# Layer-1 and layer-2 projection `u` computed with the weights stationary, then transposed on TensorE, with buffers and semaphores rearranged to match

A Trainium2 kernel in raw Bass, reviewed for correctness before it was run.

## The reference

~~~python
import numpy as np
import jax
import jax.numpy as jnp
def _softmax(x, axis=-1):
    return jax.nn.softmax(x, axis=axis)
def _gelu(x):
    return jax.nn.gelu(x, approximate=True)
def _silu(x):
    return jax.nn.silu(x)
def _sigmoid(x):
    return jax.nn.sigmoid(x)
def _layernorm(x, axis=-1, eps=1e-05):
    m = jnp.mean(x, axis=axis, keepdims=True)
    v = jnp.var(x, axis=axis, keepdims=True)
    return (x - m) / jnp.sqrt(v + eps)
def _scatter_add(tgt, idx, src, axis=0):
    return tgt.at[idx].add(src)
def _segment_sum(src, seg, n):
    return jax.ops.segment_sum(src, seg, n)
kernel_name = 'mk_dlrm_tower_d1_rec_r8_805dca'
def setup_inputs(seed: int=0):
    np.random.seed(seed)
    _w = jnp.asarray
    def _rec_inputs():
        import jax
        import jax.numpy as jnp
        _tk = jax.random.key(seed)
        dense_ctx = jax.random.normal(jax.random.fold_in(_tk, 190), (2048, 16), jnp.float32)
        ids = jnp.stack([jax.random.randint(jax.random.fold_in(_tk, 200 + f), (2048,), 0, v, jnp.int32) for f, v in enumerate([1000, 1000, 1250, 12500, 1000, 1250, 1250, 1000, 1000, 12500, 1000, 1000, 12500, 12500, 12500, 1000])], axis=1)
        tbl_0 = 0.05 * jax.random.normal(jax.random.fold_in(_tk, 500 + 0), (1000, 256), jnp.float32)
        tbl_1 = 0.05 * jax.random.normal(jax.random.fold_in(_tk, 500 + 1), (1000, 256), jnp.float32)
        tbl_2 = 0.05 * jax.random.normal(jax.random.fold_in(_tk, 500 + 2), (1250, 256), jnp.float32)
        tbl_3 = 0.05 * jax.random.normal(jax.random.fold_in(_tk, 500 + 3), (12500, 256), jnp.float32)
        tbl_4 = 0.05 * jax.random.normal(jax.random.fold_in(_tk, 500 + 4), (1000, 256), jnp.float32)
        tbl_5 = 0.05 * jax.random.normal(jax.random.fold_in(_tk, 500 + 5), (1250, 256), jnp.float32)
        tbl_6 = 0.05 * jax.random.normal(jax.random.fold_in(_tk, 500 + 6), (1250, 256), jnp.float32)
        tbl_7 = 0.05 * jax.random.normal(jax.random.fold_in(_tk, 500 + 7), (1000, 256), jnp.float32)
        tbl_8 = 0.05 * jax.random.normal(jax.random.fold_in(_tk, 500 + 8), (1000, 256), jnp.float32)
        tbl_9 = 0.05 * jax.random.normal(jax.random.fold_in(_tk, 500 + 9), (12500, 256), jnp.float32)
        tbl_10 = 0.05 * jax.random.normal(jax.random.fold_in(_tk, 500 + 10), (1000, 256), jnp.float32)
        tbl_11 = 0.05 * jax.random.normal(jax.random.fold_in(_tk, 500 + 11), (1000, 256), jnp.float32)
        tbl_12 = 0.05 * jax.random.normal(jax.random.fold_in(_tk, 500 + 12), (12500, 256), jnp.float32)
        tbl_13 = 0.05 * jax.random.normal(jax.random.fold_in(_tk, 500 + 13), (12500, 256), jnp.float32)
        tbl_14 = 0.05 * jax.random.normal(jax.random.fold_in(_tk, 500 + 14), (12500, 256), jnp.float32)
        tbl_15 = 0.05 * jax.random.normal(jax.random.fold_in(_tk, 500 + 15), (1000, 256), jnp.float32)
        _rk = jax.random.fold_in(_tk, 7)
        W_top1 = 0.125 * jax.random.normal(jax.random.fold_in(_tk, 801), (64, 512), jnp.float32)
        W_top2 = 0.0441942 * jax.random.normal(jax.random.fold_in(_tk, 802), (512, 256), jnp.float32)
        W_top3 = 0.0625 * jax.random.normal(jax.random.fold_in(_tk, 803), (256, 1), jnp.float32)
        b_top1 = jnp.zeros((512,), jnp.float32)
        b_top2 = jnp.zeros((256,), jnp.float32)
        return (dense_ctx, ids, tbl_0, tbl_1, tbl_2, tbl_3, tbl_4, tbl_5, tbl_6, tbl_7, tbl_8, tbl_9, tbl_10, tbl_11, tbl_12, tbl_13, tbl_14, tbl_15, W_top1, b_top1, W_top2, b_top2, W_top3)
    dense_ctx, ids, tbl_0, tbl_1, tbl_2, tbl_3, tbl_4, tbl_5, tbl_6, tbl_7, tbl_8, tbl_9, tbl_10, tbl_11, tbl_12, tbl_13, tbl_14, tbl_15, W_top1, b_top1, W_top2, b_top2, W_top3 = _rec_inputs()
    def _L0_rec_setup():
        import jax, jax.numpy as jnp
        import numpy as np
        B, F, E = (512, 16, 256)
        N_LAYERS = 3
        key = jax.random.key(seed)
        k1, k2, k3 = jax.random.split(key, 3)
        x = jax.random.normal(k1, (B, F, E), dtype=jnp.float32)
        Ws = jax.random.normal(k2, (N_LAYERS, F, F * F), dtype=jnp.float32) * 0.05
        bs = jax.random.normal(k3, (N_LAYERS, F), dtype=jnp.float32) * 0.05
        return {'x': x, 'Ws': Ws, 'bs': bs}
    _L0_rec_all = _L0_rec_setup()
    _L0_rec_in = {k: v for k, v in _L0_rec_all.items() if k in ('Ws', 'bs')}
    del _L0_rec_all
    return {'dense_ctx': dense_ctx, 'ids': ids, 'tbl_0': tbl_0, 'tbl_1': tbl_1, 'tbl_2': tbl_2, 'tbl_3': tbl_3, 'tbl_4': tbl_4, 'tbl_5': tbl_5, 'tbl_6': tbl_6, 'tbl_7': tbl_7, 'tbl_8': tbl_8, 'tbl_9': tbl_9, 'tbl_10': tbl_10, 'tbl_11': tbl_11, 'tbl_12': tbl_12, 'tbl_13': tbl_13, 'tbl_14': tbl_14, 'tbl_15': tbl_15, 'W_top1': W_top1, 'b_top1': b_top1, 'W_top2': W_top2, 'b_top2': b_top2, 'W_top3': W_top3, 'L0_rec_Ws': _L0_rec_in['Ws'], 'L0_rec_bs': _L0_rec_in['bs']}
def reference(dense_ctx, ids, tbl_0, tbl_1, tbl_2, tbl_3, tbl_4, tbl_5, tbl_6, tbl_7, tbl_8, tbl_9, tbl_10, tbl_11, tbl_12, tbl_13, tbl_14, tbl_15, W_top1, b_top1, W_top2, b_top2, W_top3, L0_rec_Ws, L0_rec_bs):
    import jax
    import jax.numpy as jnp
    def _L0_rec_ref(x, Ws, bs):
        import jax, jax.numpy as jnp
        import numpy as np
        B, F, E = (512, 16, 256)
        N_LAYERS = 3
        B_, F_, E_ = x.shape
        n_layers = Ws.shape[0]
        xk = x
        outs = []
        for i in range(n_layers):
            z = jnp.einsum('bfe,bge->bfge', x, xk).reshape(B_, F_ * F_, E_)
            z = jnp.swapaxes(z, 1, 2)
            z = jnp.einsum('bcl,oc->bol', z, Ws[i]) + bs[i][None, :, None]
            z = jax.nn.relu(z)
            z = jnp.sum(z, axis=-1)
            outs.append(z)
            xk = jnp.broadcast_to(z[:, :, None], (B_, F_, E_))
        return jnp.concatenate(outs, axis=1)
    e = jnp.stack([tbl_0[ids[:, 0]], tbl_1[ids[:, 1]], tbl_2[ids[:, 2]], tbl_3[ids[:, 3]], tbl_4[ids[:, 4]], tbl_5[ids[:, 5]], tbl_6[ids[:, 6]], tbl_7[ids[:, 7]], tbl_8[ids[:, 8]], tbl_9[ids[:, 9]], tbl_10[ids[:, 10]], tbl_11[ids[:, 11]], tbl_12[ids[:, 12]], tbl_13[ids[:, 13]], tbl_14[ids[:, 14]], tbl_15[ids[:, 15]]], axis=1)
    z = _L0_rec_ref(e, L0_rec_Ws, L0_rec_bs)
    z = z.reshape(z.shape[0], -1)
    h = jnp.concatenate([z, dense_ctx], axis=1)
    h = jnp.maximum(h @ W_top1 + b_top1, 0.0)
    h = jnp.maximum(h @ W_top2 + b_top2, 0.0)
    y = h @ W_top3
    return y
_drawn_inputs = setup_inputs
def setup_inputs(seed=0):
    import zlib
    import numpy as np
    out = dict(_drawn_inputs(seed))
    spreads = {'b_top1': (0.0, 2.0), 'b_top2': (0.0, 2.0)}
    factors = {'dense_ctx': 8.0}
    for name, (base, spread) in spreads.items():
        noise = np.random.default_rng([zlib.crc32(name.encode()), seed]).standard_normal(out[name].shape)
        drawn = base * np.exp(spread * noise) if base else spread * noise
        out[name] = jnp.asarray(drawn.astype(out[name].dtype))
    for name, factor in factors.items():
        out[name] = (out[name] * factor).astype(out[name].dtype)
    return out
~~~

## The kernel before

This version passed the check below.

~~~python
import concourse.bass as bass
from concourse import mybir
from contextlib import ExitStack
B, F, E, L, O = 2048, 16, 256, 3, 16
DENSE, H1, H2 = 16, 512, 256
P = 128
NB = B // P
NC = E // P
COLS = F * P
BANK = 512
FPB = BANK // P
NJ = COLS // BANK
TILE = P // NJ
FF = F * F
ROUNDS = [("dve", 1), ("act", 0), ("dve", 2), ("dve", 3), ("pool", 7), ("dve", 4), ("pool", 8), ("dve", 5),
          ("dve", 6)]
NR = len(ROUNDS)
DVE_ROUNDS = [r for r, (who, _) in enumerate(ROUNDS) if who == "dve"]
POOL_ROUNDS = [r for r, (who, _) in enumerate(ROUNDS) if who == "pool"]
SHARED = len(DVE_ROUNDS) - 1
DVE_RING = 3
BANKS = 3
NG = COLS * NC // BANK
HIN = L * O + DENSE
NQ = 4
FIRST_LOOP, LOOP_END, PERIODS = 2, (NB - 1) // 2, NB // 2
LAST = NB - 1
PLAN = dict(vector=(0, 1, "zsum", 2, "z0", "layer 2", 3, "layer 1", 4, 5),
            evacuations=(0, 0, 2, 2, 2, 2, 0, 0, 0),
            squares=(0, 0, 0, 0, 0, 0, 1, 1, 2),
            layer2=(0, 0, 0, 5, 5, 4, 2, 0, 0),
            layer1=(0, 0, 0, 0, 0, 0, 2, 4, 4),
            late=(3, 3, 0, 0, 0, 0, 0, 0, 0),
            u=3,
            outer=(3, 2))
LAST_PLAN = dict(vector=(0, 1, "zsum", 2, "z0", "layer 1", 3, "layer 2", 4, 5),
                 evacuations=(0,) * NR, squares=(0,) * NR,
                 layer2=(0, 0, 0, 0, 0, 0, 6, 5, 5),
                 layer1=(0, 0, 0, 4, 6, 6, 0, 0, 0),
                 late=PLAN["late"],
                 u=6,
                 outer=(3, 2))
SCALAR_G = (4, 4)
CHUNKS = (4, 4, 4, 2, 2)
NJOBS = 8
TOP_JOBS = {LAST - 1: (1, 1, 0, 0, 0, 0, 2, 1, 0), LAST: (0, 0, 0, 1, 1, 2, 1, 1, 1)}
EARLY_JOBS = 2
SCALAR_O = (8, 8)
POOL_O = 3
DRAIN = (("top", 1), ("old", 4), ("top", 1), ("old", 3), ("top", 1), ("layer 1", 8), ("top", 2), ("old", 3),
         ("top", 1), ("old", 3), ("top", 1), ("old", 3), ("top", 1), ("layer 2", 8))
def tower(nc, tables, ids, dense, w0, wu, bias0, bias12, identity, pick, w_top1, w_top2, w_top3, b_top1,
          b_top2, out):
    f32, i32, u32 = mybir.dt.float32, mybir.dt.int32, mybir.dt.uint32
    ALU = mybir.AluOpType
    ACT = mybir.ActivationFunctionType
    AX = mybir.AxisListType
    ds = bass.ds
    ctx = ExitStack()
    with ctx:
        def sb(name, shape, dt=f32):
            return ctx.enter_context(nc.sbuf_tensor(name, shape, dt))
        def sem(name):
            return ctx.enter_context(nc.semaphore(name))
        gathered = sb("gathered", [P, 2, F, E])
        xt = sb("xt", [P, 2, NC, COLS])
        squares = sb("squares", [P, NC, COLS])
        dve_prods = sb("dve_prods", [P, DVE_RING, NC, COLS])
        pool_prods = sb("pool_prods", [P, NC, COLS + COLS // 2])
        relus = sb("relus", [P, BANKS, BANK])
        u_sb = sb("u_sb", [P, 2, F * 2 * O])
        outer = sb("outer", [P, 2, O * FF])
        zsum = sb("zsum", [P, P])
        z0 = sb("z0", [P, 2, O])
        z1 = sb("z1", [P, 2, O])
        z2 = sb("z2", [P, 2, O])
        h_all = sb("h_all", [P, NB, HIN])
        idx_all = sb("idx_all", [P, NB * F], i32)
        idx = sb("idx", [P, 2, F], i32)
        w0_sb = sb("w0_sb", [P, NC, TILE])
        wu_sb = sb("wu_sb", [P, NC, 2 * O])
        bias0_sb = sb("bias0_sb", [P, 1])
        bias0x2 = sb("bias0x2", [P, 1])
        bias12_sb = sb("bias12_sb", [P, 2 * O])
        ident = sb("ident", [P, P])
        pick_sb = sb("pick_sb", [P, TILE])
        h2 = sb("h2", [P, 2, BANK])
        y = sb("y", [1, BANK])
        wt3 = sb("wt3", [P, 2])
        bt1 = sb("bt1", [P, 4])
        bt2 = sb("bt2", [P, 2])
        zero = sb("zero", [P, 1])
        wt1 = gathered[:, 0, 0:2, :].rearrange("p a b -> p (a b)")
        wt2 = gathered[:, 0, 2:6, :].rearrange("p k n -> p (k n)")
        h_in = gathered[:, 0, 6:8, :].rearrange("p a b -> p (a b)")
        h1 = gathered[:, 0, 8:16, :].rearrange("p (m a) b -> p m (a b)", m=4)
        old_outer = squares[:].rearrange("p c n -> p (c n)")
        ps = [ctx.enter_context(nc.psum_tensor(f"ps{i}", [P, BANK], f32)) for i in range(8)]
        ps_round, ps_tr, ps_sum, ps_u = ps[0:BANKS], ps[3:5], ps[5:7], ps[7]
        idx_loaded = sem("idx_loaded")
        idx_ready = sem("idx_ready")
        idx_copied = sem("idx_copied")
        rows_loaded = [sem("rows_loaded0"), sem("rows_loaded1")]
        first_rows_loaded = [sem(f"first_rows_loaded{i}") for i in range(NJ)]
        consts_loaded = sem("consts_loaded")
        bias_ready = sem("bias_ready")
        tr_done = sem("tr_done")
        xt_ready = sem("xt_ready")
        squares_ready = sem("squares_ready")
        dve_prods_ready = sem("dve_prods_ready")
        pool_prods_ready = sem("pool_prods_ready")
        round_done = sem("round_done")
        relu_ready = sem("relu_ready")
        sum_done = sem("sum_done")
        zsum_ready = sem("zsum_ready")
        zt_done = sem("zt_done")
        z0_ready = sem("z0_ready")
        u_done = sem("u_done")
        u_ready = sem("u_ready")
        outer_ready = [sem("outer1_ready"), sem("outer2_ready")]
        layer_done = [sem("layer1_done"), sem("layer2_done")]
        scalar_outer_ready = [sem("scalar_outer1_ready"), sem("scalar_outer2_ready")]
        old_outer_ready = sem("old_outer_ready")
        pool_outer_ready = sem("pool_outer_ready")
        vector_layer_done = sem("vector_layer_done")
        kept = sem("kept")
        dense_loaded = sem("dense_loaded")
        top_zeroed = sem("top_zeroed")
        top_loaded = sem("top_loaded")
        top_done = sem("top_done")
        top_ready = sem("top_ready")
        stored = sem("stored")
        block = ctx.enter_context(nc.Block())
        NCONST, NTOP = 7, 5
        def periods(eng, step):
            for k in range(FIRST_LOOP):
                for s in range(2):
                    step(k, s)
            with eng.Fori(FIRST_LOOP, LOOP_END) as k:
                for s in range(2):
                    step(k, s)
            for k in range(LOOP_END, PERIODS):
                for s in range(2):
                    step(k, s)
        def plan(k, s):
            return LAST_PLAN if isinstance(k, int) and 2 * k + s == LAST else PLAN
        def top_jobs(k, s, r):
            if not isinstance(k, int) or 2 * k + s not in TOP_JOBS:
                return []
            t = 2 * k + s
            start = sum(TOP_JOBS[LAST - 1]) * (t == LAST) + sum(TOP_JOBS[t][:r])
            return [divmod(i, NJOBS) for i in range(start, start + TOP_JOBS[t][r])]
        first_drain_job = sum(map(sum, TOP_JOBS.values()))
        def outer_view(l, o, n):
            return outer[:, l, FF * o:FF * (o + n)].rearrange("p (o f g) -> p o f g", o=n, f=F)
        def u_view(r, l, o, n):
            u = u_sb[:, r, :].rearrange("p (f m) -> p m f", m=2 * O)[:, O * l + o:O * l + o + n, :]
            return u.unsqueeze(3).to_broadcast([P, n, F, F])
        def z_view(z, r, n):
            return z[:, r, :].unsqueeze(1).unsqueeze(1).to_broadcast([P, n, F, F])
        def vector_g(b, l):
            return F - SCALAR_G[l] if not isinstance(b, int) or b < LAST - l else F
        def has(k, s, lag):
            return not isinstance(k, int) or 0 <= 2 * k + s - lag < NB
        def wait(eng, semaphore, value):
            if not isinstance(value, int) or value > 0:
                eng.wait_ge(semaphore, value)
        def slot(table, r):
            return range(sum(table[:r]), sum(table[:r + 1]))
        def halves(d):
            if d == F // 2:
                return [(0, d * P, 0, d * P)]
            return [(0, d * P, 0, (F - d) * P), ((F - d) * P, 0, (F - d) * P, d * P)]
        @block.gpsimd
        def _(pool):
            pool.wait_ge(idx_loaded, 16)
            def gather(k, r):
                b = 2 * k + r
                if not (isinstance(k, int) and k == 0):
                    used = NG * (b - 1)
                    pool.wait_ge(tr_done, used)
                nc.gpsimd.tensor_copy(idx[:, r, :], idx_all[:, ds(F * b, F)]).then_inc(idx_copied, 1)
                copied = b + 1
                if not isinstance(k, int):
                    copied = pool.to_reg(copied)
                pool.wait_ge(idx_loaded, 16)
                pool.wait_ge(idx_copied, copied)
                first = isinstance(k, int) and k == 0 and r == 0
                for f in range(F):
                    pool.indirect_dma_start(
                        out=gathered[:, r, f, :], out_offset=None, in_=tables[f],
                        in_offset=bass.IndirectOffsetOnAxis(ap=idx[:, r, f:f + 1].bitcast(u32), axis=0),
                    ).then_inc(first_rows_loaded[f // FPB] if first else rows_loaded[r], 16)
            def products(k, s):
                t = 2 * k + s
                pool.wait_ge(xt_ready, NG * (t + 1))
                for i, r in enumerate(POOL_ROUNDS):
                    wait(pool, round_done, NR * (t - 1) + r + 1)
                    for c in range(NC):
                        for a, b, o, n in halves(ROUNDS[r][1]):
                            last = nc.gpsimd.tensor_tensor(pool_prods[:, c, COLS * i + o:COLS * i + o + n],
                                                           xt[:, s, c, a:a + n], xt[:, s, c, b:b + n], ALU.mult)
                    last.then_inc(pool_prods_ready, 1)
                pool.wait_ge(round_done, NR * t + DVE_ROUNDS[SHARED - DVE_RING] + 1)
                for a, b, o, n in halves(ROUNDS[DVE_ROUNDS[SHARED]][1])[:1]:
                    last = nc.gpsimd.tensor_tensor(dve_prods[:, SHARED % DVE_RING, 1, o:o + n],
                                                   xt[:, s, 1, a:a + n], xt[:, s, 1, b:b + n], ALU.mult)
                last.then_inc(pool_prods_ready, 1)
            def step(k, s):
                if has(k, s, 0):
                    products(k, s)
                if has(k, s, -2):
                    gather(k + 1, s)
            gather(0, 0)
            gather(0, 1)
            periods(pool, step)
            r = (LAST - 1) % 2
            pool.wait_ge(round_done, NR * LAST + ROUNDS.index(("act", 0)) + 1)
            pool.wait_ge(u_ready, LAST)
            pool.wait_ge(layer_done[0], LAST)
            nc.gpsimd.tensor_tensor(old_outer.rearrange("p (o f g) -> p o f g", o=O, f=F), u_view(r, 1, 0, O),
                                    z_view(z1, r, O), ALU.mult).then_inc(old_outer_ready, 1)
            r = LAST % 2
            pool.wait_ge(u_ready, NB)
            for l in range(2):
                pool.wait_ge(layer_done[l], NB - 1 - l)
                pool.wait_ge((z0_ready, layer_done[0])[l], NB)
                if l:
                    pool.wait_ge(vector_layer_done, 1)
                nc.gpsimd.tensor_tensor(outer_view(l, O - POOL_O, POOL_O), u_view(r, l, O - POOL_O, POOL_O),
                                        z_view((z0, z1)[l], r, POOL_O), ALU.mult).then_inc(pool_outer_ready, 1)
        @block.sync
        def _(sp):
            sp.dma_start(idx_all[:], ids).then_inc(idx_loaded, 16)
            for dst, src in ((ident[:], identity), (w0_sb[:], w0), (wu_sb[:], wu), (bias0_sb[:], bias0),
                             (bias12_sb[:], bias12), (pick_sb[:], pick)):
                sp.dma_start(dst, src).then_inc(consts_loaded, 16)
            sp.dma_start(h_all[:, :, L * O:L * O + DENSE], dense).then_inc(consts_loaded, 16)
            sp.wait_ge(top_zeroed, 1)
            for dst, src in ((wt1[0:HIN, :], w_top1), (wt2, w_top2), (wt3[:], w_top3),
                             (bt1[:], b_top1), (bt2[:], b_top2)):
                sp.dma_start(dst, src).then_inc(top_loaded, 16)
            for n, size in enumerate(CHUNKS):
                start = P * sum(CHUNKS[:n])
                sp.wait_ge(top_ready, NJOBS * (n + 1))
                sp.dma_start(out[:, start:start + P * size], y[:, 0:P * size]).then_inc(stored, 16)
            sp.wait_ge(stored, 16 * len(CHUNKS))
        @block.vector
        def _(dve):
            nc.vector.memset(zero[:], 0.0)
            dve.wait_ge(consts_loaded, 16 * NCONST)
            nc.vector.tensor_tensor(bias0x2[:], bias0_sb[:], bias0_sb[:], ALU.add).then_inc(bias_ready, 1)
            def products(k, s, i):
                t, n_dve = 2 * k + s, len(DVE_ROUNDS)
                if i == 0:
                    dve.wait_ge(xt_ready, NG * (t + 1))
                if i >= DVE_RING:
                    dve.wait_ge(round_done, NR * t + DVE_ROUNDS[i - DVE_RING] + 1)
                else:
                    wait(dve, round_done, NR * (t - 1) + DVE_ROUNDS[i - DVE_RING] + 1)
                for c in range(NC):
                    for a, b, o, n in halves(ROUNDS[DVE_ROUNDS[i]][1])[1 if (i, c) == (SHARED, 1) else 0:]:
                        last = nc.vector.tensor_tensor(dve_prods[:, i % DVE_RING, c, o:o + n],
                                                       xt[:, s, c, a:a + n], xt[:, s, c, b:b + n], ALU.mult)
                last.then_inc(dve_prods_ready, 1)
            def outer_product(k, s, l):
                t = 2 * k + s
                r = (s - 1 - l) % 2
                z = (z0, z1)[l]
                dve.wait_ge((z0_ready, layer_done[0])[l], t - l)
                dve.wait_ge(u_ready, t - l)
                wait(dve, layer_done[l], t - 1 - l)
                g = vector_g(t - 1 - l, l)
                nc.vector.tensor_tensor(outer_view(l, 0, O)[:, :, :, 0:g], u_view(r, l, 0, O)[:, :, :, 0:g],
                                        z_view(z, r, O)[:, :, :, 0:g], ALU.mult).then_inc(outer_ready[l], 1)
            def keep(k, s, l):
                t = 2 * k + s
                lag = (1, 2, 2)[l]
                if l == 2:
                    dve.wait_ge(layer_done[1], t - 1)
                done = nc.vector.tensor_copy(h_all[:, ds(t - lag, 1), O * l:O * (l + 1)],
                                             (z0, z1, z2)[l][:, (s - lag) % 2, :].unsqueeze(1))
                if l == 2:
                    done.then_inc(kept, 1)
            def step(k, s):
                t = 2 * k + s
                if isinstance(k, int) and t == LAST - 1:
                    dve.wait_ge(tr_done, NG * LAST)
                    nc.vector.memset(h_in, 0.0)
                    nc.vector.memset(wt1, 0.0).then_inc(top_zeroed, 1)
                for part in plan(k, s)["vector"]:
                    if part == "zsum":
                        if has(k, s, 1):
                            dve.wait_ge(sum_done, NR * t)
                            nc.vector.tensor_copy(zsum[:], ps_sum[(s - 1) % 2][:, 0:P]).then_inc(zsum_ready, 1)
                    elif part == "layer 2":
                        if has(k, s, 2):
                            outer_product(k, s, 1)
                            keep(k, s, 1)
                    elif part == "z0":
                        if has(k, s, 1):
                            dve.wait_ge(zt_done, t)
                            nc.vector.tensor_copy(z0[:, (s - 1) % 2, :],
                                                  ps_sum[(s - 1) % 2][:, P:P + O]).then_inc(z0_ready, 1)
                    elif part == "layer 1":
                        if has(k, s, 1):
                            outer_product(k, s, 0)
                            keep(k, s, 0)
                    elif has(k, s, 0):
                        products(k, s, part)
                if has(k, s, 2):
                    keep(k, s, 2)
            periods(dve, step)
            dve.wait_ge(sum_done, NR * NB)
            nc.vector.tensor_copy(zsum[:], ps_sum[LAST % 2][:, 0:P]).then_inc(zsum_ready, 1)
            dve.wait_ge(zt_done, NB)
            nc.vector.tensor_copy(z0[:, LAST % 2, :], ps_sum[LAST % 2][:, P:P + O]).then_inc(z0_ready, 1)
            dve.wait_ge(u_ready, NB)
            for l in range(2):
                z, z_out = (z0, z1, z2)[l:l + 2]
                dve.wait_ge((z0_ready, layer_done[0])[l], NB)
                if l:
                    dve.wait_ge(vector_layer_done, 1)
                dve.wait_ge(layer_done[l], NB - 1 - l)
                for o, n in ((0, SCALAR_O[l]), (SCALAR_O[l], O - POOL_O - SCALAR_O[l])):
                    nc.vector.tensor_tensor(outer_view(l, o, n), u_view(LAST % 2, l, o, n),
                                            z_view(z, LAST % 2, n), ALU.mult).then_inc(outer_ready[l], 1)
                dve.wait_ge(outer_ready[l], NB + 1 - l)
                for o in range(SCALAR_O[l], O):
                    if o == O - POOL_O:
                        dve.wait_ge(pool_outer_ready, l + 1)
                    pre = outer[:, l, FF * o:FF * (o + 1)]
                    done = nc.vector.scalar_tensor_tensor(
                        out=pre, in0=pre, scalar=bias12_sb[:, O * l + o:O * l + o + 1],
                        in1=zero[:, 0:1].to_broadcast([P, FF]), op0=ALU.add, op1=ALU.max,
                        accum_out=z_out[:, LAST % 2, o:o + 1])
                done.then_inc(vector_layer_done, 1)
            for b, l in ((LAST, 0), (LAST - 1, 1), (LAST - 1, 2), (LAST, 1), (LAST, 2)):
                if l == 2:
                    dve.wait_ge(layer_done[1], b + 1)
                    if b == LAST:
                        dve.wait_ge(vector_layer_done, 2)
                done = nc.vector.tensor_copy(h_all[:, b:b + 1, O * l:O * (l + 1)],
                                             (z0, z1, z2)[l][:, b % 2, :].unsqueeze(1))
                if l == 2:
                    done.then_inc(kept, 1)
        @block.scalar
        def _(act):
            act.wait_ge(bias_ready, 1)
            def evacuate(k, r, g):
                b = 2 * k + r
                if g == 0:
                    wait(act, round_done, NR * (b - 1))
                act.wait_ge(tr_done, NG * b + g + 1)
                nc.scalar.activation(xt[:, r, g % NC, BANK * (g // NC):BANK * (g // NC + 1)], ps_tr[g % 2][:, :],
                                     ACT.Copy).then_inc(xt_ready, 1)
            def square(k, r, q):
                b = 2 * k + r
                if q == 0:
                    act.wait_ge(xt_ready, NG * (b + 1))
                    wait(act, round_done, NR * (b - 1) + ROUNDS.index(("act", 0)) + 1)
                c, half = divmod(q * NC, NQ)
                n = COLS * NC // NQ
                cols = slice(half * n // NC, half * n // NC + n)
                nc.scalar.activation(squares[:, c, cols], xt[:, r, c, cols], ACT.Square).then_inc(squares_ready, 1)
            def relu(k, s, r):
                t = 2 * k + s
                act.wait_ge(round_done, NR * t + r + 1)
                wait(act, sum_done, NR * t + r - BANKS + 1)
                n = BANK // 2 if ROUNDS[r][1] == F // 2 else BANK
                twice = ROUNDS[r][1] > 0
                nc.scalar.activation(relus[:, r % BANKS, 0:n], ps_round[r % BANKS][:, 0:n], ACT.Relu,
                                     bias=(bias0x2 if twice else bias0_sb)[:, 0:1],
                                     scale=2.0 if twice else 1.0).then_inc(relu_ready, 1)
            def scalar_products(b, parity, l):
                first = vector_g(b, l)
                if first == F:
                    return
                act.wait_ge((z0_ready, layer_done[0])[l], b + 1)
                wait(act, layer_done[l], b)
                for g in range(first, F):
                    done = nc.scalar.activation(
                        outer_view(l, 0, O)[:, :, :, g],
                        u_sb[:, parity, :].rearrange("p (f m) -> p m f", m=2 * O)[:, O * l:O * (l + 1), :],
                        ACT.Copy, scale=(z0, z1)[l][:, parity, g:g + 1])
                done.then_inc(scalar_outer_ready[l], 1)
            def layer(b, parity, l, o, products=None, last_o=O - 1):
                if o == 0 and products is None and vector_g(b, l) < F:
                    act.wait_ge(scalar_outer_ready[l], b + 1)
                if o == 0:
                    if products is None:
                        act.wait_ge(outer_ready[l], b + 1 if l == 0 or not isinstance(b, int) or b < LAST else b)
                    else:
                        act.wait_ge(old_outer_ready, 1)
                pre = (outer[:, l, :] if products is None else products)[:, FF * o:FF * (o + 1)]
                done = nc.scalar.activation(pre, pre, ACT.Relu, bias=bias12_sb[:, O * l + o:O * l + o + 1],
                                            accum_out=(z1, z2)[l][:, parity, o:o + 1])
                if o == last_o:
                    done.then_inc(layer_done[l], 1)
            def top(n, j):
                if n == 0 and j == 0:
                    act.wait_ge(top_loaded, 16 * NTOP)
                cols = P * CHUNKS[n]
                act.wait_ge(top_done, NJOBS * n + j + 1)
                bank = ps_tr[j % 2][:, 0:cols]
                if j == 0:
                    done = nc.scalar.activation(h_in[0:HIN, 0:cols], bank[0:HIN, :], ACT.Copy)
                elif j < 5:
                    done = nc.scalar.activation(h1[:, j - 1, 0:cols], bank, ACT.Relu, bias=bt1[:, j - 1:j])
                elif j < 7:
                    done = nc.scalar.activation(h2[:, j - 5, 0:cols], bank, ACT.Relu, bias=bt2[:, j - 5:j - 4])
                else:
                    if n:
                        act.wait_ge(stored, 16 * n)
                    done = nc.scalar.activation(y[:, 0:cols], bank[0:1, :], ACT.Copy)
                done.then_inc(top_ready, 1)
            def step(k, s):
                t = 2 * k + s
                for r in range(NR):
                    if has(k, s, 0):
                        relu(k, s, r)
                    if r == plan(k, s)["u"] and has(k, s, 0):
                        act.wait_ge(u_done, t + 1)
                        if SCALAR_G[1]:
                            wait(act, scalar_outer_ready[1], t - 1)
                        wait(act, outer_ready[1], t - 1)
                        nc.scalar.activation(u_sb[:, s, :], ps_u[:, :], ACT.Copy).then_inc(u_ready, 1)
                    if has(k, s, -1):
                        for g in slot(plan(k, s)["evacuations"], r):
                            evacuate(k + (s + 1) // 2, (s + 1) % 2, g)
                    if has(k, s, -1):
                        for q in slot(plan(k, s)["squares"], r):
                            square(k + (s + 1) // 2, (s + 1) % 2, q)
                    if r == plan(k, s)["outer"][1] and has(k, s, 2):
                        scalar_products(t - 2, s, 1)
                    if r == plan(k, s)["outer"][0] and has(k, s, 1):
                        scalar_products(t - 1, (s - 1) % 2, 0)
                    if has(k, s, 2):
                        for o in slot(plan(k, s)["layer2"], r):
                            layer(t - 2, s, 1, o)
                    if has(k, s, 2):
                        for o in slot(plan(k, s)["late"], r):
                            layer(t - 2, s, 0, O - sum(PLAN["late"]) + o)
                    if has(k, s, 1):
                        for o in slot(plan(k, s)["layer1"], r):
                            layer(t - 1, (s - 1) % 2, 0, o)
                    for n, j in top_jobs(k, s, r):
                        top(n, j)
            for g in range(NG):
                evacuate(0, 0, g)
            for q in range(NQ):
                square(0, 0, q)
            periods(act, step)
            job, old, new = first_drain_job, 0, [0, 0]
            for what, count in DRAIN + (("top", NJOBS * len(CHUNKS)),):
                for _ in range(count):
                    if what == "top" and job < NJOBS * len(CHUNKS):
                        top(*divmod(job, NJOBS))
                        job += 1
                    elif what == "old":
                        layer(LAST - 1, (LAST - 1) % 2, 1, old, old_outer)
                        old += 1
                    elif what != "top":
                        l = int(what[-1]) - 1
                        layer(LAST, LAST % 2, l, new[l], last_o=SCALAR_O[l] - 1)
                        new[l] += 1
        @block.tensor
        def _(pe):
            pe.wait_ge(bias_ready, 1)
            def transposes(k, r, g):
                b = 2 * k + r
                if isinstance(k, int) and b == 0:
                    pe.wait_ge(first_rows_loaded[g // NC], 16 * FPB)
                elif g == 0:
                    pe.wait_ge(rows_loaded[r], 16 * F * k + 16 * F * r)
                wait(pe, xt_ready, NG * b + g - 1)
                if isinstance(k, int) and b == LAST and g == 0:
                    pe.wait_ge(top_ready, EARLY_JOBS)
                for i in range(FPB):
                    last = nc.tensor.transpose(ps_tr[g % 2][:, P * i:P * (i + 1)],
                                               gathered[:, r, FPB * (g // NC) + i, P * (g % NC):P * (g % NC + 1)],
                                               ident[:])
                last.then_inc(tr_done, 1)
            def contract(k, s, r):
                t = 2 * k + s
                who, d = ROUNDS[r]
                n = BANK // 2 if d == F // 2 else BANK
                if who == "act":
                    pe.wait_ge(squares_ready, NQ * (t + 1))
                    src = squares[:]
                elif who == "dve":
                    i = DVE_ROUNDS.index(r)
                    pe.wait_ge(dve_prods_ready, len(DVE_ROUNDS) * t + i + 1)
                    src = dve_prods[:, i % DVE_RING, :, :]
                else:
                    i = POOL_ROUNDS.index(r)
                    pe.wait_ge(pool_prods_ready, (len(POOL_ROUNDS) + 1) * t + i + 1)
                    src = pool_prods[:, :, COLS * i:COLS * i + NJ * n]
                wait(pe, relu_ready, NR * t + r - BANKS + 1)
                for c in range(NC):
                    if r == DVE_ROUNDS[SHARED] and c == 1:
                        pe.wait_ge(pool_prods_ready, (len(POOL_ROUNDS) + 1) * (t + 1))
                    for j in range(NJ):
                        last = nc.tensor.matmul(ps_round[r % BANKS][TILE * j:TILE * (j + 1), 0:n],
                                                w0_sb[:, c, :], src[:, c, n * j:n * (j + 1)],
                                                start=(c == 0), stop=(c == NC - 1))
                last.then_inc(round_done, 1)
            def add_up(k, s, r):
                b = 2 * k + s
                pe.wait_ge(relu_ready, NR * b + r + 1)
                if r == 0:
                    wait(pe, zsum_ready, b - 1)
                for j in range(FPB // 2 if ROUNDS[r][1] == F // 2 else FPB):
                    last = nc.tensor.matmul(ps_sum[s][TILE * j:TILE * (j + 1), 0:P], pick_sb[:],
                                            relus[:, r % BANKS, P * j:P * (j + 1)],
                                            start=(r == 0), stop=(r == NR - 1))
                last.then_inc(sum_done, 1)
            def top(n, j):
                cols = P * CHUNKS[n]
                bank = ps_tr[j % 2]
                job = NJOBS * n + j
                if job >= 2:
                    pe.wait_ge(top_ready, job - 1)
                if job in (0, EARLY_JOBS):
                    pe.wait_ge(xt_ready, NG * (LAST if job == 0 else NB))
                if j == 0:
                    pe.wait_ge(kept, sum(CHUNKS[:n + 1]))
                    for i in range(CHUNKS[n]):
                        last = nc.tensor.transpose(bank[0:HIN, P * i:P * (i + 1)], h_all[:, sum(CHUNKS[:n]) + i, :],
                                                   ident[:])
                elif j < 5:
                    pe.wait_ge(top_ready, NJOBS * n + 1)
                    if n == 0 and j == 1:
                        pe.wait_ge(top_loaded, 16 * NTOP)
                    last = nc.tensor.matmul(bank[:, 0:cols], wt1[:, P * (j - 1):P * j], h_in[:, 0:cols],
                                            start=True, stop=True)
                elif j < 7:
                    m = j - 5
                    for c in range(4):
                        pe.wait_ge(top_ready, NJOBS * n + 2 + c)
                        last = nc.tensor.matmul(bank[:, 0:cols], wt2[:, H2 * c + P * m:H2 * c + P * (m + 1)],
                                                h1[:, c, 0:cols], start=(c == 0), stop=(c == 3))
                else:
                    for m in range(2):
                        pe.wait_ge(top_ready, NJOBS * n + 6 + m)
                        last = nc.tensor.matmul(bank[0:1, 0:cols], wt3[:, m:m + 1], h2[:, m, 0:cols],
                                                start=(m == 0), stop=(m == 1))
                last.then_inc(top_done, 1)
            def step(k, s):
                t = 2 * k + s
                for r in range(NR):
                    if has(k, s, 0):
                        contract(k, s, r)
                    if r == 0 and has(k, s, 1):
                        add_up(k + (s - 1) // 2, (s - 1) % 2, NR - 1)
                    if r >= 1 and has(k, s, 0):
                        add_up(k, s, r - 1)
                    if r == 2 and has(k, s, 1):
                        pe.wait_ge(zsum_ready, t)
                        nc.tensor.matmul(ps_sum[(s - 1) % 2][:, P:P + O], zsum[:], pick_sb[:, 0:O],
                                         start=True, stop=True).then_inc(zt_done, 1)
                    if has(k, s, -1):
                        for g in slot(plan(k, s)["evacuations"], r):
                            transposes(k + (s + 1) // 2, (s + 1) % 2, g)
                    if r == 1 and has(k, s, 0):
                        wait(pe, u_ready, t)
                        for f in range(F):
                            for c in range(NC):
                                last = nc.tensor.matmul(ps_u[:, 2 * O * f:2 * O * (f + 1)],
                                                        xt[:, s, c, P * f:P * (f + 1)], wu_sb[:, c, :],
                                                        start=(c == 0), stop=(c == NC - 1))
                        last.then_inc(u_done, 1)
                    for n, j in top_jobs(k, s, r):
                        top(n, j)
            for g in range(NG):
                transposes(0, 0, g)
            periods(pe, step)
            for job in range(first_drain_job, NJOBS * len(CHUNKS)):
                if job == first_drain_job:
                    add_up(LAST // 2, LAST % 2, NR - 1)
                if job == first_drain_job + 1:
                    pe.wait_ge(zsum_ready, NB)
                    nc.tensor.matmul(ps_sum[LAST % 2][:, P:P + O], zsum[:], pick_sb[:, 0:O],
                                     start=True, stop=True).then_inc(zt_done, 1)
                top(*divmod(job, NJOBS))
def kernel(**inputs):
    import numpy as np
    import concourse.bacc as bacc
    from concourse import mybir as mb
    from concourse.bass_utils import run_bass_kernel_spmd
    f4 = np.float32
    get = lambda n: np.asarray(inputs[n])
    Ws, bs = get("L0_rec_Ws"), get("L0_rec_bs")
    wt = Ws.reshape(L, O, NC, P).transpose(3, 2, 0, 1)
    w0 = np.zeros((P, NC, TILE), f4)
    w0[:, :, :O] = wt[:, :, 0]
    bias0 = np.zeros((NJ, TILE), f4)
    bias0[:, :O] = bs[0]
    pick = np.zeros((NJ, TILE, TILE), f4)
    pick[:, np.arange(O), np.arange(O)] = 1
    arrays = {f"tbl_{f}": get(f"tbl_{f}") for f in range(F)} | {
        "ids": np.ascontiguousarray(get("ids").reshape(NB, P, F).transpose(1, 0, 2)).reshape(P, NB * F),
        "dense": np.ascontiguousarray(get("dense_ctx").reshape(NB, P, DENSE).transpose(1, 0, 2)),
        "w0": w0,
        "wu": np.ascontiguousarray(wt[:, :, 1:].reshape(P, NC, 2 * O)),
        "bias0": bias0.reshape(P, 1),
        "bias12": np.ascontiguousarray(np.broadcast_to(bs[1:].reshape(1, 2 * O), (P, 2 * O))),
        "identity": np.eye(P, dtype=f4),
        "pick": pick.reshape(P, TILE),
        "w_top1": get("W_top1"),
        "w_top2": np.ascontiguousarray(get("W_top2").reshape(4, P, H2).transpose(1, 0, 2)).reshape(P, 4 * H2),
        "w_top3": np.ascontiguousarray(get("W_top3").reshape(2, P).T),
        "b_top1": np.ascontiguousarray(get("b_top1").reshape(4, P).T),
        "b_top2": np.ascontiguousarray(get("b_top2").reshape(2, P).T),
    }
    nc = bacc.Bacc("TRN2", target_bir_lowering=False, num_devices=1)
    aps = [nc.dram_tensor(f"in_{n}", a.shape, mb.dt.from_np(a.dtype), kind="ExternalInput").ap()
           for n, a in arrays.items()]
    out = nc.dram_tensor("out_y", (1, B), mb.dt.float32, kind="ExternalOutput").ap()
    tower(nc, aps[:F], *aps[F:], out)
    r = run_bass_kernel_spmd(nc, [{f"in_{n}": a for n, a in arrays.items()}], core_ids=[0])
    return np.asarray(r.results[0]["out_y"]).reshape(B, 1)
~~~

## The change

The projection of every embedding row onto the layer-1 and layer-2 weights used 32 small matmuls per block, each loading a 128-column slice of `xt` as weights. The new version keeps `wu_sb` stationary and streams `xt` in 512-column pieces into the four 32-partition strips of `ps_u`, which takes 8 matmuls. ScalarE copies the result to a single-buffered `u_sb`, TensorE transposes it back to batch-on-partitions in the same bank, and ScalarE evacuates it to the double-buffered `ut_sb`. To keep SBUF use level, the output row `y` now lives in partition 0 of `u_sb`.

~~~diff
--- before.py
+++ after.py
@@ -30,16 +30,16 @@
             squares=(0, 0, 0, 0, 0, 0, 1, 1, 2),
             layer2=(0, 0, 0, 5, 5, 4, 2, 0, 0),
             layer1=(0, 0, 0, 0, 0, 0, 2, 4, 4),
             late=(3, 3, 0, 0, 0, 0, 0, 0, 0),
-            u=3,
+            ut=3,
             outer=(3, 2))
 LAST_PLAN = dict(vector=(0, 1, "zsum", 2, "z0", "layer 1", 3, "layer 2", 4, 5),
                  evacuations=(0,) * NR, squares=(0,) * NR,
                  layer2=(0, 0, 0, 0, 0, 0, 6, 5, 5),
                  layer1=(0, 0, 0, 4, 6, 6, 0, 0, 0),
                  late=PLAN["late"],
-                 u=6,
+                 ut=6,
                  outer=(3, 2))
 SCALAR_G = (4, 4)
 CHUNKS = (4, 4, 4, 2, 2)
 NJOBS = 8
@@ -67,9 +67,10 @@
         squares = sb("squares", [P, NC, COLS])
         dve_prods = sb("dve_prods", [P, DVE_RING, NC, COLS])
         pool_prods = sb("pool_prods", [P, NC, COLS + COLS // 2])
         relus = sb("relus", [P, BANKS, BANK])
-        u_sb = sb("u_sb", [P, 2, F * 2 * O])
+        u_sb = sb("u_sb", [P, BANK])
+        ut_sb = sb("ut_sb", [P, 2, BANK])
         outer = sb("outer", [P, 2, O * FF])
         zsum = sb("zsum", [P, P])
         z0 = sb("z0", [P, 2, O])
         z1 = sb("z1", [P, 2, O])
@@ -77,16 +78,16 @@
         h_all = sb("h_all", [P, NB, HIN])
         idx_all = sb("idx_all", [P, NB * F], i32)
         idx = sb("idx", [P, 2, F], i32)
         w0_sb = sb("w0_sb", [P, NC, TILE])
-        wu_sb = sb("wu_sb", [P, NC, 2 * O])
+        wu_sb = sb("wu_sb", [P, NC, TILE])
         bias0_sb = sb("bias0_sb", [P, 1])
         bias0x2 = sb("bias0x2", [P, 1])
         bias12_sb = sb("bias12_sb", [P, 2 * O])
         ident = sb("ident", [P, P])
         pick_sb = sb("pick_sb", [P, TILE])
         h2 = sb("h2", [P, 2, BANK])
-        y = sb("y", [1, BANK])
+        y = u_sb[0:1, :]
         wt3 = sb("wt3", [P, 2])
         bt1 = sb("bt1", [P, 4])
         bt2 = sb("bt2", [P, 2])
         zero = sb("zero", [P, 1])
@@ -115,9 +116,11 @@
         zsum_ready = sem("zsum_ready")
         zt_done = sem("zt_done")
         z0_ready = sem("z0_ready")
         u_done = sem("u_done")
-        u_ready = sem("u_ready")
+        u_copied = sem("u_copied")
+        ut_done = sem("ut_done")
+        ut_ready = sem("ut_ready")
         outer_ready = [sem("outer1_ready"), sem("outer2_ready")]
         layer_done = [sem("layer1_done"), sem("layer2_done")]
         scalar_outer_ready = [sem("scalar_outer1_ready"), sem("scalar_outer2_ready")]
         old_outer_ready = sem("old_outer_ready")
@@ -153,9 +156,9 @@
         first_drain_job = sum(map(sum, TOP_JOBS.values()))
         def outer_view(l, o, n):
             return outer[:, l, FF * o:FF * (o + n)].rearrange("p (o f g) -> p o f g", o=n, f=F)
         def u_view(r, l, o, n):
-            u = u_sb[:, r, :].rearrange("p (f m) -> p m f", m=2 * O)[:, O * l + o:O * l + o + n, :]
+            u = ut_sb[:, r, :].rearrange("p (f m) -> p m f", m=TILE)[:, O * l + o:O * l + o + n, :]
             return u.unsqueeze(3).to_broadcast([P, n, F, F])
         def z_view(z, r, n):
             return z[:, r, :].unsqueeze(1).unsqueeze(1).to_broadcast([P, n, F, F])
         def vector_g(b, l):
@@ -215,14 +218,14 @@
             gather(0, 1)
             periods(pool, step)
             r = (LAST - 1) % 2
             pool.wait_ge(round_done, NR * LAST + ROUNDS.index(("act", 0)) + 1)
-            pool.wait_ge(u_ready, LAST)
+            pool.wait_ge(ut_ready, LAST)
             pool.wait_ge(layer_done[0], LAST)
             nc.gpsimd.tensor_tensor(old_outer.rearrange("p (o f g) -> p o f g", o=O, f=F), u_view(r, 1, 0, O),
                                     z_view(z1, r, O), ALU.mult).then_inc(old_outer_ready, 1)
             r = LAST % 2
-            pool.wait_ge(u_ready, NB)
+            pool.wait_ge(ut_ready, NB)
             for l in range(2):
                 pool.wait_ge(layer_done[l], NB - 1 - l)
                 pool.wait_ge((z0_ready, layer_done[0])[l], NB)
                 if l:
@@ -267,9 +270,9 @@
                 t = 2 * k + s
                 r = (s - 1 - l) % 2
                 z = (z0, z1)[l]
                 dve.wait_ge((z0_ready, layer_done[0])[l], t - l)
-                dve.wait_ge(u_ready, t - l)
+                dve.wait_ge(ut_ready, t - l)
                 wait(dve, layer_done[l], t - 1 - l)
                 g = vector_g(t - 1 - l, l)
                 nc.vector.tensor_tensor(outer_view(l, 0, O)[:, :, :, 0:g], u_view(r, l, 0, O)[:, :, :, 0:g],
                                         z_view(z, r, O)[:, :, :, 0:g], ALU.mult).then_inc(outer_ready[l], 1)
@@ -314,9 +317,9 @@
             dve.wait_ge(sum_done, NR * NB)
             nc.vector.tensor_copy(zsum[:], ps_sum[LAST % 2][:, 0:P]).then_inc(zsum_ready, 1)
             dve.wait_ge(zt_done, NB)
             nc.vector.tensor_copy(z0[:, LAST % 2, :], ps_sum[LAST % 2][:, P:P + O]).then_inc(z0_ready, 1)
-            dve.wait_ge(u_ready, NB)
+            dve.wait_ge(ut_ready, NB)
             for l in range(2):
                 z, z_out = (z0, z1, z2)[l:l + 2]
                 dve.wait_ge((z0_ready, layer_done[0])[l], NB)
                 if l:
@@ -380,9 +383,9 @@
                 wait(act, layer_done[l], b)
                 for g in range(first, F):
                     done = nc.scalar.activation(
                         outer_view(l, 0, O)[:, :, :, g],
-                        u_sb[:, parity, :].rearrange("p (f m) -> p m f", m=2 * O)[:, O * l:O * (l + 1), :],
+                        ut_sb[:, parity, :].rearrange("p (f m) -> p m f", m=TILE)[:, O * l:O * (l + 1), :],
                         ACT.Copy, scale=(z0, z1)[l][:, parity, g:g + 1])
                 done.then_inc(scalar_outer_ready[l], 1)
             def layer(b, parity, l, o, products=None, last_o=O - 1):
                 if o == 0 and products is None and vector_g(b, l) < F:
@@ -418,14 +421,17 @@
                 t = 2 * k + s
                 for r in range(NR):
                     if has(k, s, 0):
                         relu(k, s, r)
-                    if r == plan(k, s)["u"] and has(k, s, 0):
+                    if r == 1 and has(k, s, 0):
                         act.wait_ge(u_done, t + 1)
+                        nc.scalar.activation(u_sb[:], ps_u[:, :], ACT.Copy).then_inc(u_copied, 1)
+                    if r == plan(k, s)["ut"] and has(k, s, 0):
+                        act.wait_ge(ut_done, t + 1)
                         if SCALAR_G[1]:
                             wait(act, scalar_outer_ready[1], t - 1)
                         wait(act, outer_ready[1], t - 1)
-                        nc.scalar.activation(u_sb[:, s, :], ps_u[:, :], ACT.Copy).then_inc(u_ready, 1)
+                        nc.scalar.activation(ut_sb[:, s, :], ps_u[:, :], ACT.Copy).then_inc(ut_ready, 1)
                     if has(k, s, -1):
                         for g in slot(plan(k, s)["evacuations"], r):
                             evacuate(k + (s + 1) // 2, (s + 1) % 2, g)
                     if has(k, s, -1):
@@ -554,21 +560,28 @@
                     if r == 0 and has(k, s, 1):
                         add_up(k + (s - 1) // 2, (s - 1) % 2, NR - 1)
                     if r >= 1 and has(k, s, 0):
                         add_up(k, s, r - 1)
+                    if r == 2 and has(k, s, 0):
+                        pe.wait_ge(u_copied, t + 1)
+                        for i in range(FPB):
+                            last = nc.tensor.transpose(ps_u[:, P * i:P * (i + 1)], u_sb[:, P * i:P * (i + 1)],
+                                                       ident[:])
+                        last.then_inc(ut_done, 1)
                     if r == 2 and has(k, s, 1):
                         pe.wait_ge(zsum_ready, t)
                         nc.tensor.matmul(ps_sum[(s - 1) % 2][:, P:P + O], zsum[:], pick_sb[:, 0:O],
                                          start=True, stop=True).then_inc(zt_done, 1)
                     if has(k, s, -1):
                         for g in slot(plan(k, s)["evacuations"], r):
                             transposes(k + (s + 1) // 2, (s + 1) % 2, g)
-                    if r == 1 and has(k, s, 0):
-                        wait(pe, u_ready, t)
-                        for f in range(F):
-                            for c in range(NC):
-                                last = nc.tensor.matmul(ps_u[:, 2 * O * f:2 * O * (f + 1)],
-                                                        xt[:, s, c, P * f:P * (f + 1)], wu_sb[:, c, :],
+                    if r == 0 and has(k, s, 0):
+                        wait(pe, ut_ready, t)
+                        pe.wait_ge(xt_ready, NG * (t + 1))
+                        for c in range(NC):
+                            for j in range(NJ):
+                                last = nc.tensor.matmul(ps_u[TILE * j:TILE * (j + 1), :], wu_sb[:, c, :],
+                                                        xt[:, s, c, BANK * j:BANK * (j + 1)],
                                                         start=(c == 0), stop=(c == NC - 1))
                         last.then_inc(u_done, 1)
                     for n, j in top_jobs(k, s, r):
                         top(n, j)
@@ -601,9 +614,9 @@
     arrays = {f"tbl_{f}": get(f"tbl_{f}") for f in range(F)} | {
         "ids": np.ascontiguousarray(get("ids").reshape(NB, P, F).transpose(1, 0, 2)).reshape(P, NB * F),
         "dense": np.ascontiguousarray(get("dense_ctx").reshape(NB, P, DENSE).transpose(1, 0, 2)),
         "w0": w0,
-        "wu": np.ascontiguousarray(wt[:, :, 1:].reshape(P, NC, 2 * O)),
+        "wu": np.ascontiguousarray(wt[:, :, 1:].reshape(P, NC, TILE)),
         "bias0": bias0.reshape(P, 1),
         "bias12": np.ascontiguousarray(np.broadcast_to(bs[1:].reshape(1, 2 * O), (P, 2 * O))),
         "identity": np.eye(P, dtype=f4),
         "pick": pick.reshape(P, TILE),
~~~

## The check

The check is the build for the chip, then a run in the instruction-level simulator with its race detector on. The run must end, and the outputs must be finite and agree with the reference within bounds. The ways it can end:

A. it passes
B. a data race: two accesses to the same memory (SBUF, PSUM or DRAM) that nothing orders, a PSUM bank conflict among them
C. a semaphore race: a wait that different increments can meet, or an increment or clear that is not ordered with a wait and can change what the wait sees
D. deadlock or hang: instructions wait on each other for ever, whether the build finds the cycle, the simulator stops, or the run times out
E. NaN or inf turns up in an output or on the way
F. wrong values: finite, but they differ from the reference by more than the check allows
G. a read of memory that was never written or still holds another tile's data, or an access out of bounds
H. the build refuses the kernel: no space, an operand or instruction that the hardware rules do not allow, or a check of the builder such as low-precision accumulation
I. the chip stops the program with an error

## The review, before the run

**Layout.**
- The matmul puts `u` for feature f = 4j+i, output m, batch b at row 32j+m, column 128i+b.
- Transposing block i gives `ps_u[b, 128i + 32j + m]`. `rearrange("p (f m) -> p m f", m=TILE)` therefore sees feature index 4i+j, while the true feature is 4j+i, so the features are permuted.
- The permutation is harmless. Layers 1 and 2 sum `relu(u[o,f]*z[g] + b)` over all (f, g), and nothing pairs f with another f-indexed array. `u_view`, the `scalar_products` view and `old_outer` all use the same order. Only the rounding order changes.
- m still equals 16l+o, because `wt[:, :, 1:]` reshapes to 2·16 = 32 = `TILE`.

**PSUM `ps_u`.** There are four phases per block, each ordered:
- The u matmuls wait for `ut_ready` ≥ t, so the previous evacuation is done.
- The ACT copy waits for `u_done` ≥ t+1.
- The transposes wait for `u_copied` ≥ t+1.
- The second ACT copy waits for `ut_done` ≥ t+1.

With c outer and j inner, `start=(c == 0)` opens one group per 32-partition quadrant. The Trainium skill's PSUM page says the clear covers the bank within the written quadrants only, so the four groups do not disturb each other. `contract` already uses this form. All 128 rows are written before the full-bank copy, so nothing unwritten is read.

**`u_sb` reuse.** ACT rewrites it at r=1 of step t. The preceding `u_done` wait follows the transposes of step t-1 in PE order, and `ut_done` was also waited on in step t-1.

**`ut_sb` reuse.** Slot s last held block t-2. ACT waits for `outer_ready[1]` ≥ t-1, and its own `scalar_products(t-2, s, 1)` ran at r=2, before the copy at r=3 (r=6 in the last step). `scalar_products` has no `ut_ready` wait of its own. However, ACT's `u_done` wait at r=1 implies PE saw `ut_ready` ≥ t, so blocks up to t-1 have landed. The DVE and Pool waits were all renamed to `ut_ready` with unchanged counts, and no `u_ready` remains.

**`xt`.** The u matmuls moved to r=0 and gained `pe.wait_ge(xt_ready, NG * (t + 1))`. ACT satisfies that during step t-1 (r=2..5), or in the preamble for t=0. Overwriting the slot still waits for all nine rounds of its old block, the last eight of which follow the u matmuls on PE.

**Least trusted place: `y = u_sb[0:1, :]`.**
- The first write of `y` is job 7. `TOP_JOBS` puts 5 jobs in step 14. In step 15, job 5 is at r=3, job 6 at r=4, and jobs 7 and 8 at r=5.
- In that step ACT's `ut_done` wait comes only at r=6, after the `y` write, so it cannot order the write after the transposes.
- The order comes from elsewhere. `relu` at r=5 waits for `round_done` of round 5, and job 7 waits for `top_done` ≥ 8. PE issues both after the r=2 transposes, and the skill's TensorE page says matmuls finish in program order.
- The last write of `u_sb` as `u` is at r=1 of step 15, before any `y` DMA. Later chunks still wait for `stored`.

**Deadlock.**
- PE at r=2 waits for `u_copied`. ACT reaches it after `relu(1)`, which needs contract 1 and the u matmuls, both earlier on PE. The ACT work before it at r=0 is `relu(0)`, which needs only work earlier on PE, and the late layer-1 slices, which have no waits. In step 14 it also includes top job 0, which PE issues at r=0.
- ACT at r=3 waits for `ut_done`, which PE signals before contract 3.
- The wait for `outer_ready[1]` needs DVE past `z0`, hence `zt_done`. PE issues that right after the new transposes, and their prerequisite does not depend on z.
- In step 14 the transposes for block 15 need `top_ready` ≥ 2. ACT supplies it at r=1, after `u_copied`.

**Semaphores.** `u_copied`, `ut_done` and `ut_ready` each have one incrementing engine and one increment per block, 16 in all. The final waits for `LAST` and `NB` match.

**Space and build.** `u_sb` shrinks by 2 KiB per partition, `ut_sb` adds 4 KiB, and the old `y` frees 2 KiB. The net change is zero. Strip offsets 0/32/64/96, fp32 transposes and N=512 all have working precedents in the file.

Chances: A 91%, B 3%, C 1%, D 2%, E 0.5%, F 1.5%, G 0.5%, H 0.4%, I 0.1%.

Forecast: A

## The result

The version passed the check.

## Why

The run passed. No earlier try and no run with a part left out is shown, so what follows rests on reading the code.

**`ps_u`, used twice per block.** Each handover has its own semaphore.
- PE opens with `wait(pe, ut_ready, t)`.
- ACT's first copy waits for `u_done` ≥ t + 1.
- The transposes follow `pe.wait_ge(u_copied, t + 1)`.
- The second copy follows `act.wait_ge(ut_done, t + 1)`.

Each of these semaphores rises once per block. PE's first wait is also backed by a second path: before the u matmuls at r = 0, `add_up` of the previous block's round 8 waits for that round's relu, which ACT issues after its second copy.

**Four groups in one bank.** With c outside j, all four `start=(c == 0)` matmuls come before any accumulating one. Each strip `TILE * j:TILE * (j + 1)` is its own 32-partition quadrant. The Trainium skill's page "PSUM — Partial Sum Buffer" says that a first matmul clears written-bits only in the quadrants it writes, so the groups stay apart. Two such groups interleaved within one quadrant on disjoint columns would lose the first group's partial sum, because the second group's first matmul clears the first group's bits (not run).

**Feature order.** Row 32j+m and column 128i+b hold feature 4j+i. After the transposes, the view `"p (f m) -> p m f", m=TILE` numbers that feature 4i+j. The result survives because each layer sums its relu over all (f, g), and neither the bias nor z is indexed by f. A consumer pairing f with another feature-ordered array would get wrong values.

**`ut_sb`, two slots.** In step t the copy goes to slot s, last filled for block t-2. Its last readers are the layer-2 products, on DVE and on ACT. `wait(act, scalar_outer_ready[1], t - 1)` and `wait(act, outer_ready[1], t - 1)` cover both. On the read side, ACT's products for block t-1 in step t follow its `u_done` wait at r = 1. PE gave that signal only after seeing `ut_ready` ≥ t.

**`y` inside `u_sb`.**
- `TOP_JOBS` runs five jobs in step 14. Step 15 then runs job 5 at r = 3, job 6 at r = 4 and jobs 7 and 8 at r = 5.
- Job 7 writes `y` after `act.wait_ge(top_done, NJOBS * n + j + 1)`, which is 8. PE reaches that job after the last `u` transposes at r = 2.
- ACT's own `ut_done` wait comes only at r = 6 in that step, so the order comes from the `round_done` wait of `relu` at r = 5 and from the `top_done` wait.
- Job 7 placed at r = 1 would let ACT overwrite row 0 of `u_sb` while the transposes still had to read it (not run).

**Earlier matmuls.** At r = 0 the new wait on `xt_ready` protects the read of `xt`. The order would also follow through `contract` of round 0, because DVE waits for the same count before product 0.

**Progress.** PE stops at r = 2 for `u_copied`. ACT produces it after `relu` of round 1, which needs only PE work issued earlier. In step 14 ACT also runs top job 0 before it, and PE issues that job at r = 0.

The evidence does not settle which waits are strictly needed, how close the values came to the bounds, or whether the change made the kernel faster.

## On a chip

The pass leaves open whether a chip agrees in timing and in the last bits of the values. The rule the strip-wise accumulation leans on, clearing per bank and quadrant, is reported as measured on trn2 silicon by the Trainium skill's page "PSUM — Partial Sum Buffer". No run of this kernel on a chip is shown.

## The review in hindsight

The forecast was right. Two steps decided it.

The first was working out the element order after the transposes and then asking whether any consumer cares. The review found 4i+j against 4j+i and closed it with "nothing pairs f with another f-indexed array".

The second was counting the top jobs in steps 14 and 15. That showed that "ACT's `ut_done` wait comes only at r=6, after the `y` write", and that the order comes from `round_done` and `top_done` instead.

One argument was thinner than the code. For the reuse of `ut_sb`, the review says that ACT's own `scalar_products(t-2, s, 1)` "ran at r=2". That is program order only. The code has a completion wait there, `wait(act, scalar_outer_ready[1], t - 1)`, and that line makes the order explicit. The conclusion does not change.

## What to carry to other kernels

When a matmul's stationary and moving operands are swapped and a transpose restores the layout, write out the index of one element through each step, then check every consumer for dependence on that order. When one PSUM bank serves two phases per trip, list every handover and match each with a semaphore and a count. When a small buffer is folded into a larger one, find the last reader of the old contents and the first writer of the new in the trip where they meet, and name the wait that links them.
